# FFN up-projection produces the hidden layer already transposed; ScalarE stages each routed tile's expert w1 for the stationary side; the unit pipeline is shortened by one stage

A Trainium2 kernel in raw Bass, reviewed for correctness before it was run.

## The reference

~~~python
import numpy as np
import jax
import jax.numpy as jnp
def _softmax(x, axis=-1):
    return jax.nn.softmax(x, axis=axis)
def _gelu(x):
    return jax.nn.gelu(x, approximate=True)
def _silu(x):
    return jax.nn.silu(x)
def _sigmoid(x):
    return jax.nn.sigmoid(x)
def _layernorm(x, axis=-1, eps=1e-05):
    m = jnp.mean(x, axis=axis, keepdims=True)
    v = jnp.var(x, axis=axis, keepdims=True)
    return (x - m) / jnp.sqrt(v + eps)
def _scatter_add(tgt, idx, src, axis=0):
    return tgt.at[idx].add(src)
def _segment_sum(src, seg, n):
    return jax.ops.segment_sum(src, seg, n)
kernel_name = 'mk_macaron_d1_jaxref_r8_150ebf'
def setup_inputs(seed: int=0):
    np.random.seed(seed)
    _w = jnp.asarray
    def _L0_attn_setup():
        import jax, jax.numpy as jnp
        import numpy as np
        B, S, E = (2, 512, 128)
        H = 16
        W = 32
        def _chunk3(x):
            prev = jnp.pad(x[:, :-1], ((0, 0), (1, 0), (0, 0), (0, 0), (0, 0)))
            nxt = jnp.pad(x[:, 1:], ((0, 0), (0, 1), (0, 0), (0, 0), (0, 0)))
            return jnp.stack([prev, x, nxt], axis=-1)
        key = jax.random.key(seed)
        ks = jax.random.split(key, 4)
        hs = jax.random.normal(ks[0], (B, S, E), jnp.float32)
        def lin(k):
            kw, kb = jax.random.split(k)
            return (jax.random.normal(kw, (E, E), jnp.float32) * 0.02, jax.random.normal(kb, (E,), jnp.float32) * 0.02)
        Wq, bq = lin(ks[1])
        Wk, bk = lin(ks[2])
        Wv, bv = lin(ks[3])
        return {'hidden_states': hs, 'Wq': Wq, 'bq': bq, 'Wk': Wk, 'bk': bk, 'Wv': Wv, 'bv': bv}
    _L0_attn_in = _L0_attn_setup()
    def _L0_ffn_setup():
        import jax, jax.numpy as jnp
        import numpy as np
        D_MODEL = 128
        N_EXPERTS = 8
        TOP_K = 2
        HIDDEN = 4 * D_MODEL
        key = jax.random.key(seed)
        ks = jax.random.split(key, 6)
        B, S = (2, 256)
        x = jax.random.normal(ks[0], (B, S, D_MODEL), dtype=jnp.float32)
        shared_w1 = jax.random.normal(ks[1], (HIDDEN, D_MODEL), dtype=jnp.float32) * 0.02
        shared_w2 = jax.random.normal(ks[2], (D_MODEL, HIDDEN), dtype=jnp.float32) * 0.02
        experts_w1 = jax.random.normal(ks[3], (N_EXPERTS, HIDDEN, D_MODEL), dtype=jnp.float32) * 0.02
        experts_w2 = jax.random.normal(ks[4], (N_EXPERTS, D_MODEL, HIDDEN), dtype=jnp.float32) * 0.02
        gate_w = jax.random.normal(ks[5], (N_EXPERTS, D_MODEL), dtype=jnp.float32) * 0.02
        return {'x': x, 'shared_w1': shared_w1, 'shared_w2': shared_w2, 'experts_w1': experts_w1, 'experts_w2': experts_w2, 'gate_w': gate_w}
    _L0_ffn_in = _L0_ffn_setup()
    _d = {'L0_attn_hidden_states': _L0_attn_in['hidden_states'], 'L0_attn_Wq': _L0_attn_in['Wq'], 'L0_attn_bq': _L0_attn_in['bq'], 'L0_attn_Wk': _L0_attn_in['Wk'], 'L0_attn_bk': _L0_attn_in['bk'], 'L0_attn_Wv': _L0_attn_in['Wv'], 'L0_attn_bv': _L0_attn_in['bv'], 'L0_ffn_shared_w1': _L0_ffn_in['shared_w1'], 'L0_ffn_shared_w2': _L0_ffn_in['shared_w2'], 'L0_ffn_experts_w1': _L0_ffn_in['experts_w1'], 'L0_ffn_experts_w2': _L0_ffn_in['experts_w2'], 'L0_ffn_gate_w': _L0_ffn_in['gate_w']}
    _x0 = _d['L0_attn_hidden_states']
    _d['L0_attn_hidden_states'] = jax.random.normal(jax.random.fold_in(jax.random.key(seed), 1), (2, 1024, 128), dtype=_x0.dtype)
    del _x0
    return _d
def reference(L0_attn_hidden_states, L0_attn_Wq, L0_attn_bq, L0_attn_Wk, L0_attn_bk, L0_attn_Wv, L0_attn_bv, L0_ffn_shared_w1, L0_ffn_shared_w2, L0_ffn_experts_w1, L0_ffn_experts_w2, L0_ffn_gate_w):
    def _L0_attn_ref(hidden_states, Wq, bq, Wk, bk, Wv, bv):
        import jax, jax.numpy as jnp
        import numpy as np
        B, S, E = (2, 512, 128)
        H = 16
        W = 32
        def _chunk3(x):
            prev = jnp.pad(x[:, :-1], ((0, 0), (1, 0), (0, 0), (0, 0), (0, 0)))
            nxt = jnp.pad(x[:, 1:], ((0, 0), (0, 1), (0, 0), (0, 0), (0, 0)))
            return jnp.stack([prev, x, nxt], axis=-1)
        b, s, e = hidden_states.shape
        h, w = (H, W)
        d = e // h
        nc = s // w
        q = (hidden_states @ Wq.T + bq) * (1.0 / np.sqrt(d))
        k = hidden_states @ Wk.T + bk
        v = hidden_states @ Wv.T + bv
        q = q.reshape(b, s, h, d)
        k = k.reshape(b, s, h, d)
        v = v.reshape(b, s, h, d)
        cq = q.reshape(b, nc, w, h, d)
        ck3 = _chunk3(k.reshape(b, nc, w, h, d))
        scores = jnp.einsum('bcxhd,bcyhde->bcxhey', cq, ck3).reshape(b, s, h, 3 * w)
        ii = jnp.arange(w)[:, None]
        cc = jnp.arange(w + 1)[None, :]
        beg_mask = cc < w - ii
        end_mask = cc >= w - ii
        neg_inf = jnp.array(-jnp.inf, scores.dtype)
        beg = jnp.where(beg_mask[None, :, None, :], neg_inf, scores[:, :w, :, :w + 1])
        scores = scores.at[:, :w, :, :w + 1].set(beg)
        end = jnp.where(end_mask[None, :, None, :], neg_inf, scores[:, s - w:, :, 3 * w - (w + 1):])
        scores = scores.at[:, s - w:, :, 3 * w - (w + 1):].set(end)
        probs = jax.nn.softmax(scores.astype(jnp.float32), axis=-1).astype(hidden_states.dtype)
        cp = probs.reshape(b, nc, w, h, 3, w)
        cv3 = _chunk3(v.reshape(b, nc, w, h, d))
        attn = jnp.einsum('bcwhpd,bcdhep->bcwhe', cp, cv3).reshape(b, s, h, d)
        return attn.reshape(b, s, e)
    def _L0_ffn_ref(x, shared_w1, shared_w2, experts_w1, experts_w2, gate_w):
        import jax, jax.numpy as jnp
        import numpy as np
        D_MODEL = 128
        N_EXPERTS = 8
        TOP_K = 2
        HIDDEN = 4 * D_MODEL
        B, S, D = x.shape
        T = B * S
        x_flat = x.reshape(T, D)
        shared = jnp.einsum('td,dh->th', x_flat, shared_w1.T)
        shared = jnp.einsum('th,hd->td', jax.nn.silu(shared), shared_w2.T)
        gate_logits = x_flat @ gate_w.T
        top_k_gates, top_k_idx = jax.lax.top_k(gate_logits, TOP_K)
        top_k_gates = jax.nn.softmax(top_k_gates, axis=1)
        gates = jnp.zeros((T, N_EXPERTS), dtype=x.dtype)
        gates = gates.at[jnp.arange(T)[:, None], top_k_idx].set(top_k_gates)
        h = jnp.einsum('td,ehd->teh', x_flat, experts_w1)
        expert_out = jnp.einsum('teh,edh->ted', jax.nn.silu(h), experts_w2)
        selected = jnp.einsum('ted,te->td', expert_out, gates)
        return (shared + selected).reshape(B, S, D)
    x = L0_attn_hidden_states
    x = x + 0.5 * _L0_ffn_ref(_layernorm(x, axis=-1), L0_ffn_shared_w1, L0_ffn_shared_w2, L0_ffn_experts_w1, L0_ffn_experts_w2, L0_ffn_gate_w)
    x = x + _L0_attn_ref(_layernorm(x, axis=-1), L0_attn_Wq, L0_attn_bq, L0_attn_Wk, L0_attn_bk, L0_attn_Wv, L0_attn_bv)
    x = x + 0.5 * _L0_ffn_ref(_layernorm(x, axis=-1), L0_ffn_shared_w1, L0_ffn_shared_w2, L0_ffn_experts_w1, L0_ffn_experts_w2, L0_ffn_gate_w)
    return x
_drawn_inputs = setup_inputs
def setup_inputs(seed=0):
    import zlib
    import numpy as np
    out = dict(_drawn_inputs(seed))
    spreads = {}
    factors = {'L0_attn_Wq': 8.0,
     'L0_attn_bq': 26.34,
     'L0_attn_Wk': 8.0,
     'L0_attn_bk': 64.0,
     'L0_attn_bv': 2.703}
    for name, (base, spread) in spreads.items():
        noise = np.random.default_rng([zlib.crc32(name.encode()), seed]).standard_normal(out[name].shape)
        drawn = base * np.exp(spread * noise) if base else spread * noise
        out[name] = jnp.asarray(drawn.astype(out[name].dtype))
    for name, factor in factors.items():
        out[name] = (out[name] * factor).astype(out[name].dtype)
    return out
~~~

## The kernel before

This version passed the check below.

Parts that the change does not touch are left out, as marked.

~~~python
import numpy as np
import concourse.bass as bass
from concourse import mybir
from contextlib import ExitStack
P = 128
B, S, D = 2, 1024, 128
HID, NEXP = 512, 8
SHARED = NEXP
TILES = S // P
KCH = HID // P
SLOT_TILES = (2 * S + NEXP * (P - 1)) // P
ROUTED = B * SLOT_TILES
UNITS = B * TILES + ROUTED
ROUTED0 = [B * TILES, 0]
SHARED0 = [0, ROUTED]
SHARED_BEFORE = [B * TILES, B * TILES]
HEADS, HD, W = 16, 8, 32
CHUNKS = S // W
CPB = P // W
HG = 4
KEYS = 3 * W
VG = W + 1
EPS = 1e-5
MASKED = -1.0e30
_WIDTHS = [("ident", P), ("tri", P), ("ones", P), ("sel", W), ("rep", P), ("beg", KEYS), ("end", KEYS),
           ("qmask", HG), ("gmask", HG), ("dmask", HG), ("rank", NEXP), ("cum", NEXP * NEXP), ("tile_no", SLOT_TILES),
           ("neg_half", TILES)]
CONST = {}
# ... lines 29 to 32 left out
NCONST = _at
def shape_constants():
# ... lines 35 to 51 left out
    put("rank", np.tile(NEXP - np.arange(NEXP), (P, 1)))
    put("cum", np.tile((np.arange(NEXP)[None, :] <= np.arange(NEXP)[:, None]).ravel(), (P, 1)))
    put("tile_no", np.tile(np.arange(SLOT_TILES), (P, 1)))
    put("neg_half", np.full((P, TILES), -0.5))
    return c
def macaron_kernel(nc, x_in, consts, w1t, w2t, gate_wt, wqt, wkt, wvt, bqk, bv_rows, out):
    f32, bf16, i32 = mybir.dt.float32, mybir.dt.bfloat16, mybir.dt.int32
    ALU, ACT, AX = mybir.AluOpType, mybir.ActivationFunctionType, mybir.AxisListType
    ctx = ExitStack()
    with ctx:
        def sb(name, shape, dt=f32):
            return ctx.enter_context(nc.sbuf_tensor(name, shape, dt))
        def sem(name):
            return ctx.enter_context(nc.semaphore(name))
        rows = [nc.dram_tensor(f"expert_rows{b}", (SLOT_TILES * P, D), f32).ap() for b in range(B)]
        yrows = [nc.dram_tensor(f"expert_out{b}", (SLOT_TILES * P, D), f32).ap() for b in range(B)]
        vpad = [nc.dram_tensor(f"v_padded{b}", (S + 2 * W, HG * VG), f32).ap() for b in range(B)]
# ... lines 69 to 95 left out
        rden = sb("rden", [P, TILES])
        gate = sb("gate", [P, B, 2, TILES])
        count = sb("count", [P, NEXP], i32)
        ntile = sb("ntile", [P, NEXP])
# ... lines 100 to 102 left out
        slot = sb("slot", [P, TILES, NEXP])
        slot2 = sb("slot2", [P, 2, TILES, NEXP])
        slotf = sb("slotf", [P, 2, TILES])
        slot_i = sb("slot_i", [P, B, 2, TILES], i32)
        passed = sb("passed", [1, SLOT_TILES, NEXP])
        tile_ef = sb("tile_ef", [1, SLOT_TILES])
        tile_e = sb("tile_e", [1, ROUTED], i32)
        xrow = sb("xrow", [P, 4, D])
        xt = sb("xt", [P, 2, P])
        th = sb("th", [P, 2, HID])
        act = sb("act", [P, 2, HID])
        act_t = sb("act_t", [P, 2, KCH * P])
        yall = sb("yall", [P, ROUTED, D])
        got = sb("got", [P, 2, TILES, D])
        kt = sb("kt", [P, B, HG, S + 2 * W])
        bkg = sb("bkg", [P, HG])
        vsb = sb("vsb", [P, TILES, HG, VG])
        vend = sb("vend", [W, HG, VG])
        vwin = sb("vwin", [KEYS, B, CHUNKS, HG * VG])
        qbd = sb("qbd", [P, 2, P * HG])
        mx = sb("mx", [P, 2, CPB])
# ... lines 124 to 126 left out
        HALF = HG // 2 * CPB
# ... lines 128 to 130 left out
        ps = ctx.enter_context(nc.psum_tensor("ps", [P, 8, 512], f32))
        H_BANK = S_BANK = 0
        TURN_BANK, ROW_BANK, Y_BANK, O_BANK = 2, 3, 4, 4
        Q_BANK = PICK_BANK = 6
        PICK_AT = P
        SIDE_RUN, SIDE_ATTN = (6, 7), (3, 7)
        const_in, w_shared_in, w_in, qkv_in, zeroed = (sem(n) for n in ("const_in", "w_shared_in", "w_in", "qkv_in", "zeroed"))
        x_arrived = [sem(f"x_arrived{b}") for b in range(B)]
        zero_set, preset, bf_ready = sem("zero_set"), sem("preset"), sem("bf_ready")
        dve_step = sem("dve_step")
        vare_ready, rstd_ready, xn_ready = sem("vare_ready"), sem("rstd_ready"), sem("xn_ready")
        half_turned, half_copied = sem("half_turned"), sem("half_copied")
        logits_ready, chosen_ready, pos_ready = sem("logits_ready"), sem("chosen_ready"), sem("pos_ready")
        gap_ready, egap_ready, route_ready = sem("gap_ready"), sem("egap_ready"), sem("route_ready")
        scattered = [sem(f"scattered{b}") for b in range(B)]
        row_in = [sem(f"row_in{i}") for i in range(4)]
        xt_turned, xt_ready, h_ready, th_ready, act_ready = (sem(n) for n in ("xt_turned", "xt_ready", "h_ready", "th_ready", "act_ready"))
        act_turned, act_t_ready, y_ready, y_copied = (sem(n) for n in ("act_turned", "act_t_ready", "y_ready", "y_copied"))
        y_stored = [sem(f"y_stored{b}") for b in range(B)]
        gathered = [sem(f"gathered{t}") for t in range(TILES)]
        k_proj, k_ready, v_proj, v_ready, v_stored, vwin_in = (sem(n) for n in ("k_proj", "k_ready", "v_proj", "v_ready", "v_stored", "vwin_in"))
        q_proj, q_ready, s_ready, mx_ready, cen_ready, prob_ready = (sem(n) for n in ("q_proj", "q_ready", "s_ready", "mx_ready", "cen_ready", "prob_ready"))
        prob_turned, prob_t_ready, o_ready, omix_ready, sel_ready, x2_ready = (sem(n) for n in ("prob_turned", "prob_t_ready", "o_ready", "omix_ready", "sel_ready", "x2_ready"))
        rsum_ready, rmask_ready, bkg_ready = sem("rsum_ready"), sem("rmask_ready"), sem("bkg_ready")
        combined, stored = sem("combined"), sem("stored")
        GROUPS = [(lo, min(lo + 4, SLOT_TILES)) for lo in range(0, SLOT_TILES, 4)]
        V_PAD = 2 * B
        AU = TILES * HG
        R0B0, R0B1, A_B0, A_B1, R1B0, R1B1 = range(6)
        def routed(r, i):
            return ROUTED0[r] <= i < ROUTED0[r] + ROUTED
        def unit_no(r, i):
            return r * UNITS + i
        def routed_no(r, i):
            return r * ROUTED + (i - ROUTED0[r])
        block = ctx.enter_context(nc.Block())
        @block.sync
        def _(sp):
            sp.dma_start(x[:, 0:TILES], x_in[0].rearrange("(t p) d -> p t d", p=P)).then_inc(x_arrived[0], 16)
            sp.dma_start(w1[:, SHARED], w1t[:, SHARED]).then_inc(w_shared_in, 16)
            sp.dma_start(w2[:, SHARED], w2t[:, SHARED]).then_inc(w_shared_in, 16)
            sp.dma_start(x[:, TILES:], x_in[1].rearrange("(t p) d -> p t d", p=P)).then_inc(x_arrived[1], 16)
            sp.dma_start(w1[:, 0:NEXP], w1t[:, 0:NEXP]).then_inc(w_in, 16)
            sp.dma_start(w2[:, 0:NEXP], w2t[:, 0:NEXP]).then_inc(w_in, 16)
            for dst, src in ((wq, wqt), (wk, wkt), (wv, wvt), (bias, bqk), (bv, bv_rows)):
                sp.dma_start(dst[:, :], src).then_inc(qkv_in, 16)
# ... lines 177 to 180 left out
            def load_rows(r, b, lo, n):
                for j in range(n):
# ... lines 183 to 185 left out
                    k = no % 4 if isinstance(lo, int) else (r * ROUTED + b * SLOT_TILES + j) % 4
                    sp.dma_start(xrow[:, k], rows[b][bass.ds((lo + j) * P, P), :]).then_inc(row_in[k], 16)
            def store_y(r, b, lo, n):
                sp.wait_ge(y_copied, lo + (unit_no(r, ROUTED0[r]) + b * SLOT_TILES + n))
                sp.dma_start(yrows[b][bass.ds(lo * P, n * P), :].rearrange("(t p) d -> p t d", p=P),
                             yall[:, bass.ds(lo + b * SLOT_TILES, n), :]).then_inc(y_stored[b], 16)
            def last_stores(r, b, groups):
                for lo, hi in groups:
# ... lines 194 to 224 left out
            for b in range(B):
                for h in range(2):
                    lo, n = h * TILES // 2, TILES // 2
                    sp.wait_ge(y_copied, unit_no(1, SHARED0[1]) + b * TILES + lo + n)
                    sp.dma_start(out[b, lo * P:(lo + n) * P].rearrange("(t p) d -> p t d", p=P),
                                 x[:, b * TILES + lo:b * TILES + lo + n]).then_inc(stored, 16)
            sp.wait_ge(stored, 16 * 2 * B)
        @block.gpsimd
        def _(pool):
# ... lines 234 to 242 left out
            def scatter(f, b):
                pool.wait_ge(route_ready, f * B + b + 1)
                if f == 0:
                    pool.wait_ge(zeroed, 16 * B)
                for t in range(TILES):
                    for k in range(2):
                        pool.indirect_dma_start(
                            out=rows[b], out_offset=bass.IndirectOffsetOnAxis(ap=slot_i[:, b, k, t:t + 1], axis=0),
                            in_=xn[:, b * TILES + t, :], in_offset=None).then_inc(scattered[b], 16)
            def gather(f, b):
                if f * B + b:
                    pool.wait_ge(combined, (f * B + b) * TILES)
                pool.wait_ge(y_stored[b], 16 * len(GROUPS) * (f + 1))
                for t in range(TILES):
                    for k in range(2):
                        pool.indirect_dma_start(
                            out=got[:, k, t, :], out_offset=None, in_=yrows[b],
                            in_offset=bass.IndirectOffsetOnAxis(ap=slot_i[:, b, k, t:t + 1], axis=0)).then_inc(gathered[t], 16)
            norm(R0B0)
            pool.memset(vsb[:, :, :, W:VG], 1.0).then_inc(preset, 1)
# ... lines 263 to 278 left out
        def _(s):
# ... lines 280 to 283 left out
            for b in range(B):
                s.dma_start(rows[b].rearrange("(t p) d -> p t d", p=P),
                            zero[:, :].unsqueeze(1).to_broadcast([P, SLOT_TILES, D])).then_inc(zeroed, 16)
            def copy_halves(n, b, banks):
                for h in range(2):
                    s.wait_ge(half_turned, 2 * n + h + 1)
                    lo = b * TILES + 4 * h
                    s.activation(xnt[:, lo:lo + 4, :].rearrange("p t n -> p (t n)"), ps[:, banks[h], :], ACT.Copy).then_inc(half_copied, 1)
            def exp_gap(r):
                s.wait_ge(gap_ready, r + 1)
                s.activation(egap[:, :], gap[:, :], ACT.Exp).then_inc(egap_ready, 1)
            def keys(b, banks):
                if b == 0:
                    s.wait_ge(preset, 6)
                    s.wait_ge(bkg_ready, 1)
                for h in range(2):
                    s.wait_ge(k_proj, 2 * b + h + 1)
                    for g in range(HG):
                        last = s.activation(kt[:, b, g, W + h * 512:W + (h + 1) * 512], ps[:, banks[h], :], ACT.Identity,
                                            bias=bkg[:, g:g + 1], scale=const("gmask")[:, g:g + 1])
                    last.then_inc(k_ready, 1)
            def copy_act(no, k):
                s.wait_ge(act_turned, no + 1)
                if not isinstance(no, int) or no >= 2:
                    s.wait_ge(y_ready, no - 1)
                s.activation(act_t[:, k, :], ps[:, TURN_BANK, :], ACT.Copy, scale=0.5).then_inc(act_t_ready, 1)
            def tanh(no, k):
                s.wait_ge(h_ready, no + 1)
                if not isinstance(no, int) or no >= 2:
                    s.wait_ge(act_ready, no - 1)
                s.activation(th[:, k, :], ps[:, H_BANK + k, :], ACT.Tanh, scale=0.5).then_inc(th_ready, 1)
            def units(r, lo, hi):
                def unit(i, k):
                    if not (isinstance(i, int) and i < 2):
                        copy_act(i + (unit_no(r, 0) - 2), k)
                    tanh(i + unit_no(r, 0), k)
                while r == 0 and lo < min(4, hi):
                    unit(lo, lo % 2)
                    lo += 1
                if hi - lo >= 6:
                    even = lo + (hi - lo) // 2 * 2
                    with s.Fori(lo, even - 1, 2) as i:
                        for j in range(2):
                            unit(i + j, (lo + j) % 2)
                    lo = even
                for i in range(lo, hi):
                    unit(i, i % 2)
            def drain(r):
                for i in range(UNITS - 2, UNITS):
                    copy_act(unit_no(r, i), i % 2)
            def exp(no, k):
                s.wait_ge(cen_ready, no + 1)
                if not isinstance(no, int) or no >= 2:
                    s.wait_ge(prob_turned, no - 1)
                s.activation(prob[:, k], cen[:, k], ACT.Exp).then_inc(prob_ready, 1)
            def copy_prob(no, k):
                s.wait_ge(prob_turned, no + 1)
                if not isinstance(no, int) or no >= 2:
                    s.wait_ge(o_ready, no - 1)
                s.activation(prob_t[:, k, :], ps[0:KEYS, TURN_BANK, :], ACT.Copy).then_inc(prob_t_ready, 1)
            def attn(b, lo, hi):
                v0 = b * AU
                def unit(v, k):
# ... lines 347 to 352 left out
                if hi - lo >= 6 and lo >= 1:
                    even = lo + (hi - lo) // 2 * 2
                    with s.Fori(lo, even - 1, 2) as v:
                        for j in range(2):
                            unit(v + j, (lo + j) % 2)
                    lo = even
                for v in range(lo, hi):
                    unit(v, v % 2)
            copy_halves(R0B0, 0, SIDE_RUN)
            units(0, 0, 2)
            exp_gap(0)
            units(0, 2, 8)
            copy_halves(R0B1, 1, SIDE_RUN)
            units(0, 8, 10)
            exp_gap(1)
            units(0, 10, 58)
            copy_halves(A_B0, 0, SIDE_RUN)
            units(0, 58, 59)
            keys(0, SIDE_RUN)
            units(0, 59, UNITS)
            drain(0)
            attn(0, 0, 26)
            copy_halves(A_B1, 1, SIDE_ATTN)
            attn(0, 26, 27)
            keys(1, SIDE_ATTN)
            attn(0, 27, AU)
            copy_prob(AU - 1, 1)
            attn(1, 0, 5)
            copy_halves(R1B0, 0, SIDE_ATTN)
            attn(1, 5, 9)
            exp_gap(2)
            attn(1, 9, AU)
            copy_prob(2 * AU - 1, 1)
            units(1, 0, 4)
            copy_halves(R1B1, 1, SIDE_RUN)
            units(1, 4, 6)
            exp_gap(3)
            units(1, 6, UNITS)
            drain(1)
        @block.tensor
        def _(pe):
            def turn_halves(n, b, banks):
                pe.wait_ge(xn_ready, n + 1)
                for h in range(2):
                    for t in range(4):
                        last = pe.transpose(ps[:, banks[h], t * P:(t + 1) * P], xn[:, b * TILES + 4 * h + t, :], ident)
                    last.then_inc(half_turned, 1)
            def logits(n, b, banks):
                pe.wait_ge(half_copied, 2 * n + 2)
                for t in range(TILES):
                    last = pe.matmul(ps[:, banks[0], t * NEXP:(t + 1) * NEXP], xnt[:, b * TILES + t, :], gw[:, :],
                                     start=True, stop=True)
                last.then_inc(logits_ready, 1)
            def ranks(r, banks):
                pe.wait_ge(chosen_ready, r + 1)
# ... lines 408 to 411 left out
                pe.matmul(ps[:, banks[1], 0:(TILES + 1) * NEXP], tri_bf[:, :], chosen[:, :, :].rearrange("p t e -> p (t e)"),
                          start=False, stop=True, skip_group_check=True).then_inc(pos_ready, 1)
            def key_proj(n, b, banks):
                pe.wait_ge(half_copied, 2 * n + 2)
                if b == 0:
                    pe.wait_ge(qkv_in, 16 * 5)
                for h in range(2):
                    lo = b * TILES + 4 * h
                    pe.matmul(ps[:, banks[h], :], wk[:, :], xnt[:, lo:lo + 4, :].rearrange("p t n -> p (t n)"),
                              start=True, stop=True).then_inc(k_proj, 1)
            def value_proj(b, banks):
                for h in range(2):
                    pe.wait_ge(k_ready, 2 * b + h + 1)
                    for t in range(4):
                        last = pe.matmul(ps[:, banks[h], t * P:(t + 1) * P], xnt[:, b * TILES + 4 * h + t, :], wv[:, :],
                                         start=True, stop=True)
                    last.then_inc(v_proj, 1)
            expert = {}
            def turn_rows(r, i):
                no = routed_no(r, i)
                pe.wait_ge(row_in[no % 4], 16 * (no // 4 + 1))
                if no >= 1:
                    pe.wait_ge(xt_ready, no)
                pe.transpose(ps[:, ROW_BANK, 0:P], xrow[:, no % 4, :], ident).then_inc(xt_turned, 1)
                x_at = i - ROUTED0[r]
                expert[i] = pe.value_load(tile_e[0:1, x_at:x_at + 1], min_val=0, max_val=NEXP - 1)
            def up(r, i):
                no = unit_no(r, i)
                if no >= 2:
                    pe.wait_ge(act_ready, no - 1)
                if routed(r, i):
                    pe.wait_ge(xt_ready, routed_no(r, i) + 1)
                    pe.matmul(ps[:, H_BANK + i % 2, :], xt[:, routed_no(r, i) % 2, :],
                              w1[:, bass.ds(expert[i], 1), :].rearrange("p a n -> p (a n)"), start=True, stop=True)\
                      .then_inc(h_ready, 1)
                else:
                    pe.matmul(ps[:, H_BANK + i % 2, :], xnt[:, i - SHARED0[r], :], w1[:, SHARED, :], start=True, stop=True)\
                      .then_inc(h_ready, 1)
            def down(r, i):
                no = unit_no(r, i)
                pe.wait_ge(act_t_ready, no + 1)
                if no >= 2:
                    pe.wait_ge(y_copied, no - 1)
                for c in range(KCH):
                    w = w2[:, bass.ds(expert[i], 1), c, :].rearrange("p a n -> p (a n)") if routed(r, i) else w2[:, SHARED, c, :]
                    last = pe.matmul(ps[:, Y_BANK + i % 2, 0:D], act_t[:, i % 2, c * P:(c + 1) * P], w,
                                     start=(c == 0), stop=(c == KCH - 1))
                last.then_inc(y_ready, 1)
                expert.pop(i, None)
            def turn_act(r, i):
                no = unit_no(r, i)
                pe.wait_ge(act_ready, no + 1)
                if no >= 1:
                    pe.wait_ge(act_t_ready, no)
                for c in range(KCH):
                    last = pe.transpose(ps[:, TURN_BANK, c * P:(c + 1) * P], act[:, i % 2, c * P:(c + 1) * P], ident)
                last.then_inc(act_turned, 1)
            def units(r, lo, hi):
                for i in range(lo, hi):
                    if i < UNITS:
                        up(r, i)
                    if i + 1 < UNITS and routed(r, i + 1):
                        turn_rows(r, i + 1)
                    if i >= 2:
                        down(r, i - 2)
                    if 1 <= i <= UNITS:
                        turn_act(r, i - 1)
            def q_block(b, blk):
                no = b * TILES + blk
                if no:
                    pe.wait_ge(q_ready, no)
                if max(no - 2, b * TILES) > 0:
                    pe.wait_ge(x2_ready, max(no - 2, b * TILES))
                pe.matmul(ps[:, Q_BANK, 0:P], wq[:, :], xnt[:, b * TILES + blk, :], start=True, stop=True).then_inc(q_proj, 1)
            def scores(b, v):
                blk, g, no = v // HG, v % HG, b * AU + v
# ... lines 488 to 491 left out
                for c in range(CPB):
# ... lines 493 to 497 left out
                    if mask:
                        last = pe.matmul(dst, rep, const(mask), start=False, stop=True)
                last.then_inc(s_ready, 1)
            def turn_prob(b, v):
                no = b * AU + v
# ... lines 503 to 505 left out
                for c in range(CPB):
                    last = pe.transpose(ps[0:KEYS, TURN_BANK, c * P:(c + 1) * P], prob[:, v % 2, c, :], ident)
                last.then_inc(prob_turned, 1)
            def mix(b, v):
                blk, g, no = v // HG, v % HG, b * AU + v
# ... lines 511 to 514 left out
                for c in range(CPB):
                    at = ((g % 2) * CPB + c) * VG
                    last = pe.matmul(ps[:, O_BANK + half % 2, at:at + VG], prob_t[:, v % 2, c * P:(c + 1) * P],
                                     vwin[:, b, blk * CPB + c, g * VG:(g + 1) * VG], start=True, stop=True)
                last.then_inc(o_ready, 1)
            def pick(b, blk):
                no = b * TILES + blk
                pe.wait_ge(omix_ready, 2 * no + 2)
                pe.wait_ge(q_ready, min(no + 3, (b + 1) * TILES))
                if no >= 1:
                    pe.wait_ge(x2_ready, no)
                for c in range(CPB):
                    last = pe.matmul(ps[c * W:(c + 1) * W, PICK_BANK, PICK_AT:PICK_AT + D], sel,
                                     omix[:, :, :, :].rearrange("p z (g c) n -> p (z g) c n", c=CPB)[:, :, c, :],
                                     start=True, stop=True)
                last.then_inc(sel_ready, 1)
            def attn(b, lo, hi):
                for v in range(lo, hi):
                    if v < AU:
# ... lines 534 to 550 left out
            turn_halves(R0B1, 1, SIDE_RUN)
            units(0, 7, 8)
            logits(R0B1, 1, SIDE_RUN)
            units(0, 8, 11)
            ranks(1, SIDE_RUN)
            units(0, 11, ROUTED0[0] - 1)
            pe.wait_ge(route_ready, B)
            pe.wait_ge(w_in, 16 * 2)
            units(0, ROUTED0[0] - 1, 57)
            turn_halves(A_B0, 0, SIDE_RUN)
            units(0, 57, 58)
            key_proj(A_B0, 0, SIDE_RUN)
            units(0, 58, 60)
            value_proj(0, SIDE_RUN)
            units(0, 60, UNITS + 2)
            pe.wait_ge(act_t_ready, UNITS)
            pe.wait_ge(y_copied, UNITS)
            pe.wait_ge(v_ready, 2)
            q_block(0, 0)
            attn(0, 0, 2)
            pe.wait_ge(vwin_in, 16 * 3)
            attn(0, 2, 26)
            turn_halves(A_B1, 1, SIDE_ATTN)
            attn(0, 26, 27)
            key_proj(A_B1, 1, SIDE_ATTN)
# ... lines 576 to 589 left out
            pick(1, TILES - 1)
            pe.wait_ge(route_ready, 3)
            pe.wait_ge(x2_ready, B * TILES)
            turn_rows(1, 0)
            units(1, 0, 4)
            turn_halves(R1B1, 1, SIDE_RUN)
            logits(R1B1, 1, SIDE_RUN)
            units(1, 4, 7)
            ranks(3, SIDE_RUN)
            units(1, 7, SLOT_TILES - 1)
            pe.wait_ge(route_ready, 4)
            units(1, SLOT_TILES - 1, UNITS + 2)
        @block.vector
        def _(v):
            steps = [0]
            def step(ins):
                steps[0] += 1
                ins.then_inc(dve_step, 1)
                v.wait_ge(dve_step, steps[0])
            def norm_stats(b):
                for t in range(TILES):
                    last = v.bn_stats(stats[:, t, :], x[:, b * TILES + t, :])
                step(last)
            def norm_var(b):
                for t in range(TILES):
                    last = v.bn_aggr(mv[:, t, :], stats[:, t, :])
                step(last)
                v.tensor_scalar(vare[:, :], mv[:, :, 1], EPS, None, ALU.add).then_inc(vare_ready, 1)
            def norm_apply(n, b):
                v.wait_ge(rstd_ready, n + 1)
                for t in range(TILES):
                    last = v.tensor_scalar(xn[:, b * TILES + t, :], x[:, b * TILES + t, :], mv[:, t, 0:1], rstd[:, t:t + 1],
                                           ALU.subtract, ALU.mult)
                last.then_inc(xn_ready, 1)
            def over_experts(a):
                return a.unsqueeze(2).to_broadcast([P, TILES, NEXP])
            rank = const("rank").unsqueeze(1).to_broadcast([P, TILES, NEXP])
            def choose(k):
# ... lines 628 to 630 left out
                step(v.tensor_reduce(best[:, :], hit[:, :, :], AX.X, ALU.max))
                step(v.tensor_tensor(onehot[:, k], rank, over_experts(best[:, :]), ALU.is_equal))
            def first_choice(r, banks):
                v.wait_ge(logits_ready, r + 1)
                step(v.tensor_copy(logit[:, :, :], ps[:, banks[0], 0:TILES * NEXP].rearrange("p (t e) -> p t e", e=NEXP)))
                choose(0)
            def second_choice():
                step(v.scalar_tensor_tensor(logit[:, :, :], onehot[:, 0], -3.0e38, logit[:, :, :], ALU.mult, ALU.add))
                choose(1)
                v.tensor_tensor(chosen[:, 0:TILES, :], onehot[:, 0], onehot[:, 1], ALU.add).then_inc(chosen_ready, 1)
                v.tensor_tensor(gap[:, :], top[:, 1, :], top[:, 0, :], ALU.subtract).then_inc(gap_ready, 1)
            def gates(r, b):
                v.wait_ge(egap_ready, r + 1)
                step(v.tensor_scalar(rden[:, :], egap[:, :], 1.0, None, ALU.add))
                step(v.reciprocal(rden[:, :], rden[:, :]))
                step(v.tensor_scalar(gate[:, b, 0, :], rden[:, :], 0.5, None, ALU.mult))
                step(v.tensor_tensor(gate[:, b, 1, :], gate[:, b, 0, :], egap[:, :], ALU.mult))
            def expert_tiles(r, b, banks):
                v.wait_ge(pos_ready, r + 1)
                step(v.tensor_scalar(count[:, :], ps[:, banks[1], TILES * NEXP:(TILES + 1) * NEXP], float(P - 1), None, ALU.add))
                step(v.tensor_scalar(count[:, :], count[:, :], P.bit_length() - 1, None, ALU.logical_shift_right))
                step(v.tensor_copy(ntile[:, :], count[:, :]))
                step(v.tensor_tensor(ends8[:, :, :], ntile[:, :].unsqueeze(1).to_broadcast([P, NEXP, NEXP]),
                                     const("cum").rearrange("p (a c) -> p a c", c=NEXP), ALU.mult))
                step(v.tensor_reduce(end_tile[:, :], ends8[:, :, :], AX.X, ALU.add))
                step(v.tensor_tensor(passed[:, :, :], end_tile[0:1, :].unsqueeze(1).to_broadcast([1, SLOT_TILES, NEXP]),
                                     const("tile_no")[0:1, :].unsqueeze(2).to_broadcast([1, SLOT_TILES, NEXP]), ALU.is_le))
                step(v.tensor_reduce(tile_ef[:, :], passed[:, :, :], AX.X, ALU.add))
                step(v.tensor_scalar(tile_e[:, b * SLOT_TILES:(b + 1) * SLOT_TILES], tile_ef[:, :], float(NEXP - 1), None, ALU.min))
            def expert_rows(b, banks):
                pos = ps[:, banks[1], 0:TILES * NEXP].rearrange("p (t e) -> p t e", e=NEXP)
# ... lines 662 to 666 left out
                step(v.tensor_reduce(slotf[:, :, :], slot2[:, :, :, :], AX.X, ALU.add))
                v.tensor_copy(slot_i[:, b, :, :], slotf[:, :, :]).then_inc(route_ready, 1)
            def combine(f, b, t):
                v.wait_ge(gathered[t], 16 * 2 * (f * B + b + 1))
                xs = x[:, b * TILES + t, :]
                step(v.scalar_tensor_tensor(xs, got[:, 0, t, :], gate[:, b, 0, t:t + 1], xs, ALU.mult, ALU.add))
                v.scalar_tensor_tensor(xs, got[:, 1, t, :], gate[:, b, 1, t:t + 1], xs, ALU.mult, ALU.add).then_inc(combined, 1)
                v.wait_ge(combined, (f * B + b) * TILES + t + 1)
            def copy_xt(r, no, k):
                v.wait_ge(xt_turned, no + 1)
                if not isinstance(no, int) or no >= 2:
                    v.wait_ge(h_ready, no - 1 + SHARED_BEFORE[r])
                v.tensor_copy(xt[:, k, :], ps[:, ROW_BANK, 0:P]).then_inc(xt_ready, 1)
            def silu(no, k):
                v.wait_ge(th_ready, no + 1)
                if not isinstance(no, int) or no >= 2:
                    v.wait_ge(act_turned, no - 1)
                v.scalar_tensor_tensor(act[:, k, :], th[:, k, :], 1.0, ps[:, H_BANK + k, :], ALU.add, ALU.mult).then_inc(act_ready, 1)
            def take_y(r, i, k, is_routed):
                v.wait_ge(y_ready, i + (unit_no(r, 0) + 1))
                y = ps[:, Y_BANK + k, 0:D]
                if is_routed:
                    at = i - ROUTED0[r]
                    v.tensor_copy(yall[:, bass.ds(at, 1), :].rearrange("p a n -> p (a n)"), y).then_inc(y_copied, 1)
                else:
                    xs = x[:, i - SHARED0[r], :]
                    if r == 1:
                        v.wait_ge(combined, (2 * B - 1) * TILES + max(0, i - SHARED0[1] - TILES + 1))
                    v.scalar_tensor_tensor(xs, y, 0.5, xs, ALU.mult, ALU.add).then_inc(y_copied, 1)
            def unit(r, i):
                if i + 1 < UNITS and routed(r, i + 1):
                    copy_xt(r, routed_no(r, i + 1), (i + 1) % 2)
                silu(unit_no(r, i), i % 2)
                if i >= 2:
                    take_y(r, i - 2, i % 2, routed(r, i - 2))
            def routed_units(r, lo, hi):
                assert (hi - lo) % 2 == 0 and routed(r, lo - 2) and routed(r, hi)
                with v.Fori(lo, hi - 1, 2) as i:
                    for j in range(2):
                        k = (lo + j) % 2
                        copy_xt(r, i + (routed_no(r, 0) + j + 1), 1 - k)
                        silu(i + (unit_no(r, 0) + j), k)
                        take_y(r, i + (j - 2), k, True)
            def drain(r):
                for i in range(UNITS - 2, UNITS):
                    take_y(r, i, i % 2, routed(r, i))
            qmask = const("qmask").unsqueeze(1).to_broadcast([P, P, HG])
            def values(b, banks):
                for h in range(2):
                    v.wait_ge(v_proj, 2 * b + h + 1)
                    for g in range(HG):
                        last = v.tensor_tensor(vsb[:, 4 * h:4 * h + 4, g, 0:W],
                                               ps[:, banks[h], :].rearrange("p (t g n) -> p t g n", g=HG, n=W)[:, :, g, :],
                                               bv[:, g * W:(g + 1) * W].unsqueeze(1).to_broadcast([P, 4, W]), ALU.add)
                    last.then_inc(v_ready, 1)
            def spread_q(no, ring):
                v.wait_ge(q_proj, no + 1)
                if not isinstance(no, int) or no >= 2:
                    v.wait_ge(s_ready, (no - 1) * HG)
                v.scalar_tensor_tensor(qbd[:, ring, :].rearrange("p (q h) -> p q h", h=HG),
                                       ps[:, Q_BANK, 0:P].unsqueeze(2).to_broadcast([P, P, HG]), bias[:, 0:1],
                                       qmask, ALU.add, ALU.mult).then_inc(q_ready, 1)
            def centre(no, k):
                sc = ps[:, S_BANK + k, 0:CPB * KEYS].rearrange("p (c n) -> p c n", n=KEYS)
# ... lines 731 to 737 left out
            def residual(no):
                v.wait_ge(sel_ready, no + 1)
                xb = x[:, bass.ds(no, 1), :].rearrange("p a n -> p (a n)")
                v.tensor_tensor(xb, ps[:, PICK_BANK, PICK_AT:PICK_AT + D], xb, ALU.add).then_inc(x2_ready, 1)
            def attn_unit(b, blk, g, ring):
                no = blk + b * TILES
# ... lines 744 to 753 left out
            def weigh_half(no, z):
# ... lines 755 to 758 left out
                v.tensor_tensor(rmask[:, z], rsum[:, z, :].unsqueeze(2).to_broadcast([P, HALF, HG]),
                                const("dmask").unsqueeze(1).to_broadcast([P, HALF, HG]), ALU.mult).then_inc(rmask_ready, 1)
                if not isinstance(no, int) or no >= 1:
                    v.wait_ge(sel_ready, no)
                v.wait_ge(rmask_ready, no * 2 + (z + 1))
                v.tensor_tensor(omix[:, z].rearrange("p a (h d) -> p a h d", d=HD),
                                o[:, :, 0:W].rearrange("p a (h d) -> p a h d", d=HD),
                                rmask[:, z].unsqueeze(3).to_broadcast([P, HALF, HG, HD]), ALU.mult).then_inc(omix_ready, 1)
            def attn_blocks(b, lo, hi):
                with v.Fori(lo, hi - 1, 2) as blk:
                    for j in range(2):
# ... lines 770 to 815 left out
            routed_units(0, 18, 46)
            v.wait_ge(y_copied, B * TILES)
            for t in range(TILES):
                unit(0, 46 + t)
# ... lines 820 to 827 left out
            v.wait_ge(qkv_in, 16 * 5)
            v.tensor_scalar(bkg[:, :], const("gmask"), bias[:, 1:2], None, ALU.mult).then_inc(bkg_ready, 1)
            unit(0, 58)
            unit(0, 59)
# ... lines 832 to 910 left out
def kernel(**inputs):
# ... lines 912 to 930 left out
    args = [nc.dram_tensor(k, v.shape, mybir.dt.from_np(v.dtype), kind="ExternalInput").ap() for k, v in arrays.items()]
    out = nc.dram_tensor("out", (B, S, D), mybir.dt.float32, kind="ExternalOutput").ap()
# ... lines 933 to 936 left out
~~~

## The change

The feed-forward units no longer turn the activations on TensorE. The up-projection now runs as four matmuls with w1 chunks stationary and the tokens moving, so the hidden layer lands with hidden units on partitions and feeds the down-projection directly. ScalarE, freed from copying the turned activations, loads each routed tile's expert number and copies that expert's w1 into a two-slot buffer `w1u` one unit ahead. The dropped factor 0.5 moves into the gates and the shared update (0.5 becomes 0.25), and the down-projection follows one unit behind instead of two.

~~~diff
--- before.py
+++ after.py
@@ -108,11 +108,11 @@
         tile_ef = sb("tile_ef", [1, SLOT_TILES])
         tile_e = sb("tile_e", [1, ROUTED], i32)
         xrow = sb("xrow", [P, 4, D])
         xt = sb("xt", [P, 2, P])
-        th = sb("th", [P, 2, HID])
-        act = sb("act", [P, 2, HID])
-        act_t = sb("act_t", [P, 2, KCH * P])
+        th = sb("th", [P, 2, KCH * P])
+        act = sb("act", [P, 2, KCH * P])
+        w1u = sb("w1u", [P, 2, HID])
         yall = sb("yall", [P, ROUTED, D])
         got = sb("got", [P, 2, TILES, D])
         kt = sb("kt", [P, B, HG, S + 2 * W])
         bkg = sb("bkg", [P, HG])
@@ -144,9 +144,9 @@
         gap_ready, egap_ready, route_ready = sem("gap_ready"), sem("egap_ready"), sem("route_ready")
         scattered = [sem(f"scattered{b}") for b in range(B)]
         row_in = [sem(f"row_in{i}") for i in range(4)]
         xt_turned, xt_ready, h_ready, th_ready, act_ready = (sem(n) for n in ("xt_turned", "xt_ready", "h_ready", "th_ready", "act_ready"))
-        act_turned, act_t_ready, y_ready, y_copied = (sem(n) for n in ("act_turned", "act_t_ready", "y_ready", "y_copied"))
+        w1u_ready, y_ready, y_copied = (sem(n) for n in ("w1u_ready", "y_ready", "y_copied"))
         y_stored = [sem(f"y_stored{b}") for b in range(B)]
         gathered = [sem(f"gathered{t}") for t in range(TILES)]
         k_proj, k_ready, v_proj, v_ready, v_stored, vwin_in = (sem(n) for n in ("k_proj", "k_ready", "v_proj", "v_ready", "v_stored", "vwin_in"))
         q_proj, q_ready, s_ready, mx_ready, cen_ready, prob_ready = (sem(n) for n in ("q_proj", "q_ready", "s_ready", "mx_ready", "cen_ready", "prob_ready"))
@@ -301,37 +301,31 @@
                     for g in range(HG):
                         last = s.activation(kt[:, b, g, W + h * 512:W + (h + 1) * 512], ps[:, banks[h], :], ACT.Identity,
                                             bias=bkg[:, g:g + 1], scale=const("gmask")[:, g:g + 1])
                     last.then_inc(k_ready, 1)
-            def copy_act(no, k):
-                s.wait_ge(act_turned, no + 1)
-                if not isinstance(no, int) or no >= 2:
-                    s.wait_ge(y_ready, no - 1)
-                s.activation(act_t[:, k, :], ps[:, TURN_BANK, :], ACT.Copy, scale=0.5).then_inc(act_t_ready, 1)
+            def place_w1(r, i, k):
+                e = s.value_load(tile_e[0:1, bass.ds(i - ROUTED0[r], 1)], min_val=0, max_val=NEXP - 1)
+                no = i + routed_no(r, 0)
+                if not isinstance(i, int) or no >= 2:
+                    s.wait_ge(h_ready, no - 1 + SHARED_BEFORE[r])
+                s.activation(w1u[:, k, :], w1[:, bass.ds(e, 1), :].rearrange("p a n -> p (a n)"), ACT.Copy).then_inc(w1u_ready, 1)
             def tanh(no, k):
                 s.wait_ge(h_ready, no + 1)
                 if not isinstance(no, int) or no >= 2:
                     s.wait_ge(act_ready, no - 1)
                 s.activation(th[:, k, :], ps[:, H_BANK + k, :], ACT.Tanh, scale=0.5).then_inc(th_ready, 1)
             def units(r, lo, hi):
-                def unit(i, k):
-                    if not (isinstance(i, int) and i < 2):
-                        copy_act(i + (unit_no(r, 0) - 2), k)
-                    tanh(i + unit_no(r, 0), k)
-                while r == 0 and lo < min(4, hi):
-                    unit(lo, lo % 2)
-                    lo += 1
-                if hi - lo >= 6:
-                    even = lo + (hi - lo) // 2 * 2
-                    with s.Fori(lo, even - 1, 2) as i:
-                        for j in range(2):
-                            unit(i + j, (lo + j) % 2)
-                    lo = even
                 for i in range(lo, hi):
-                    unit(i, i % 2)
-            def drain(r):
-                for i in range(UNITS - 2, UNITS):
-                    copy_act(unit_no(r, i), i % 2)
+                    unit(r, i, i % 2)
+            def unit(r, i, k):
+                if not isinstance(i, int) or routed(r, i + 1) and i + 1 < UNITS:
+                    place_w1(r, i + 1, 1 - k)
+                tanh(i + unit_no(r, 0), k)
+            def routed_units(r, lo, hi):
+                assert routed(r, lo + 1) and routed(r, hi) and (hi - lo) % 2 == 0
+                with s.Fori(lo, hi - 1, 2) as i:
+                    for j in range(2):
+                        unit(r, i + j, (lo + j) % 2)
             def exp(no, k):
                 s.wait_ge(cen_ready, no + 1)
                 if not isinstance(no, int) or no >= 2:
                     s.wait_ge(prob_turned, no - 1)
@@ -364,14 +358,18 @@
             units(0, 2, 8)
             copy_halves(R0B1, 1, SIDE_RUN)
             units(0, 8, 10)
             exp_gap(1)
-            units(0, 10, 58)
+            units(0, 10, 16)
+            s.wait_ge(route_ready, B)
+            s.wait_ge(w_in, 16 * 2)
+            units(0, 16, 18)
+            routed_units(0, 18, 56)
+            units(0, 56, 58)
             copy_halves(A_B0, 0, SIDE_RUN)
             units(0, 58, 59)
             keys(0, SIDE_RUN)
             units(0, 59, UNITS)
-            drain(0)
             attn(0, 0, 26)
             copy_halves(A_B1, 1, SIDE_ATTN)
             attn(0, 26, 27)
             keys(1, SIDE_ATTN)
@@ -382,14 +380,19 @@
             attn(1, 5, 9)
             exp_gap(2)
             attn(1, 9, AU)
             copy_prob(2 * AU - 1, 1)
+            s.wait_ge(route_ready, 3)
+            place_w1(1, 0, 0)
             units(1, 0, 4)
             copy_halves(R1B1, 1, SIDE_RUN)
             units(1, 4, 6)
             exp_gap(3)
-            units(1, 6, UNITS)
-            drain(1)
+            units(1, 6, 8)
+            routed_units(1, 8, 22)
+            s.wait_ge(route_ready, 4)
+            routed_units(1, 22, 44)
+            units(1, 44, UNITS)
         @block.tensor
         def _(pe):
             def turn_halves(n, b, banks):
                 pe.wait_ge(xn_ready, n + 1)
@@ -440,43 +443,35 @@
                 if no >= 2:
                     pe.wait_ge(act_ready, no - 1)
                 if routed(r, i):
                     pe.wait_ge(xt_ready, routed_no(r, i) + 1)
-                    pe.matmul(ps[:, H_BANK + i % 2, :], xt[:, routed_no(r, i) % 2, :],
-                              w1[:, bass.ds(expert[i], 1), :].rearrange("p a n -> p (a n)"), start=True, stop=True)\
-                      .then_inc(h_ready, 1)
+                    pe.wait_ge(w1u_ready, routed_no(r, i) + 1)
+                    w, rows_t = w1u[:, routed_no(r, i) % 2, :], xt[:, routed_no(r, i) % 2, :]
                 else:
-                    pe.matmul(ps[:, H_BANK + i % 2, :], xnt[:, i - SHARED0[r], :], w1[:, SHARED, :], start=True, stop=True)\
-                      .then_inc(h_ready, 1)
+                    w, rows_t = w1[:, SHARED, :], xnt[:, i - SHARED0[r], :]
+                for c in range(KCH):
+                    last = pe.matmul(ps[:, H_BANK + i % 2, c * P:(c + 1) * P], w[:, c * P:(c + 1) * P], rows_t,
+                                     start=True, stop=True)
+                last.then_inc(h_ready, 1)
             def down(r, i):
                 no = unit_no(r, i)
-                pe.wait_ge(act_t_ready, no + 1)
+                pe.wait_ge(act_ready, no + 1)
                 if no >= 2:
                     pe.wait_ge(y_copied, no - 1)
                 for c in range(KCH):
                     w = w2[:, bass.ds(expert[i], 1), c, :].rearrange("p a n -> p (a n)") if routed(r, i) else w2[:, SHARED, c, :]
-                    last = pe.matmul(ps[:, Y_BANK + i % 2, 0:D], act_t[:, i % 2, c * P:(c + 1) * P], w,
+                    last = pe.matmul(ps[:, Y_BANK + i % 2, 0:D], act[:, i % 2, c * P:(c + 1) * P], w,
                                      start=(c == 0), stop=(c == KCH - 1))
                 last.then_inc(y_ready, 1)
                 expert.pop(i, None)
-            def turn_act(r, i):
-                no = unit_no(r, i)
-                pe.wait_ge(act_ready, no + 1)
-                if no >= 1:
-                    pe.wait_ge(act_t_ready, no)
-                for c in range(KCH):
-                    last = pe.transpose(ps[:, TURN_BANK, c * P:(c + 1) * P], act[:, i % 2, c * P:(c + 1) * P], ident)
-                last.then_inc(act_turned, 1)
             def units(r, lo, hi):
                 for i in range(lo, hi):
                     if i < UNITS:
                         up(r, i)
                     if i + 1 < UNITS and routed(r, i + 1):
                         turn_rows(r, i + 1)
-                    if i >= 2:
-                        down(r, i - 2)
-                    if 1 <= i <= UNITS:
-                        turn_act(r, i - 1)
+                    if i >= 1:
+                        down(r, i - 1)
             def q_block(b, blk):
                 no = b * TILES + blk
                 if no:
                     pe.wait_ge(q_ready, no)
@@ -561,10 +556,10 @@
             units(0, 57, 58)
             key_proj(A_B0, 0, SIDE_RUN)
             units(0, 58, 60)
             value_proj(0, SIDE_RUN)
-            units(0, 60, UNITS + 2)
-            pe.wait_ge(act_t_ready, UNITS)
+            units(0, 60, UNITS + 1)
+            pe.wait_ge(act_ready, UNITS)
             pe.wait_ge(y_copied, UNITS)
             pe.wait_ge(v_ready, 2)
             q_block(0, 0)
             attn(0, 0, 2)
@@ -597,9 +592,9 @@
             units(1, 4, 7)
             ranks(3, SIDE_RUN)
             units(1, 7, SLOT_TILES - 1)
             pe.wait_ge(route_ready, 4)
-            units(1, SLOT_TILES - 1, UNITS + 2)
+            units(1, SLOT_TILES - 1, UNITS + 1)
         @block.vector
         def _(v):
             steps = [0]
             def step(ins):
@@ -642,9 +637,9 @@
             def gates(r, b):
                 v.wait_ge(egap_ready, r + 1)
                 step(v.tensor_scalar(rden[:, :], egap[:, :], 1.0, None, ALU.add))
                 step(v.reciprocal(rden[:, :], rden[:, :]))
-                step(v.tensor_scalar(gate[:, b, 0, :], rden[:, :], 0.5, None, ALU.mult))
+                step(v.tensor_scalar(gate[:, b, 0, :], rden[:, :], 0.25, None, ALU.mult))
                 step(v.tensor_tensor(gate[:, b, 1, :], gate[:, b, 0, :], egap[:, :], ALU.mult))
             def expert_tiles(r, b, banks):
                 v.wait_ge(pos_ready, r + 1)
                 step(v.tensor_scalar(count[:, :], ps[:, banks[1], TILES * NEXP:(TILES + 1) * NEXP], float(P - 1), None, ALU.add))
@@ -679,9 +674,9 @@
                 v.tensor_copy(xt[:, k, :], ps[:, ROW_BANK, 0:P]).then_inc(xt_ready, 1)
             def silu(no, k):
                 v.wait_ge(th_ready, no + 1)
                 if not isinstance(no, int) or no >= 2:
-                    v.wait_ge(act_turned, no - 1)
+                    v.wait_ge(y_ready, no - 1)
                 v.scalar_tensor_tensor(act[:, k, :], th[:, k, :], 1.0, ps[:, H_BANK + k, :], ALU.add, ALU.mult).then_inc(act_ready, 1)
             def take_y(r, i, k, is_routed):
                 v.wait_ge(y_ready, i + (unit_no(r, 0) + 1))
                 y = ps[:, Y_BANK + k, 0:D]
@@ -691,25 +686,25 @@
                 else:
                     xs = x[:, i - SHARED0[r], :]
                     if r == 1:
                         v.wait_ge(combined, (2 * B - 1) * TILES + max(0, i - SHARED0[1] - TILES + 1))
-                    v.scalar_tensor_tensor(xs, y, 0.5, xs, ALU.mult, ALU.add).then_inc(y_copied, 1)
+                    v.scalar_tensor_tensor(xs, y, 0.25, xs, ALU.mult, ALU.add).then_inc(y_copied, 1)
             def unit(r, i):
                 if i + 1 < UNITS and routed(r, i + 1):
                     copy_xt(r, routed_no(r, i + 1), (i + 1) % 2)
                 silu(unit_no(r, i), i % 2)
-                if i >= 2:
-                    take_y(r, i - 2, i % 2, routed(r, i - 2))
+                if i >= 1:
+                    take_y(r, i - 1, (i - 1) % 2, routed(r, i - 1))
             def routed_units(r, lo, hi):
-                assert (hi - lo) % 2 == 0 and routed(r, lo - 2) and routed(r, hi)
+                assert (hi - lo) % 2 == 0 and routed(r, lo - 1) and routed(r, hi)
                 with v.Fori(lo, hi - 1, 2) as i:
                     for j in range(2):
                         k = (lo + j) % 2
                         copy_xt(r, i + (routed_no(r, 0) + j + 1), 1 - k)
                         silu(i + (unit_no(r, 0) + j), k)
-                        take_y(r, i + (j - 2), k, True)
+                        take_y(r, i + (j - 1), 1 - k, True)
             def drain(r):
-                for i in range(UNITS - 2, UNITS):
+                for i in range(UNITS - 1, UNITS):
                     take_y(r, i, i % 2, routed(r, i))
             qmask = const("qmask").unsqueeze(1).to_broadcast([P, P, HG])
             def values(b, banks):
                 for h in range(2):
~~~

## The check

The check is the build for the chip, then a run in the instruction-level simulator with its race detector on. The run must end, and the outputs must be finite and agree with the reference within bounds. The ways it can end:

A. it passes
B. a data race: two accesses to the same memory (SBUF, PSUM or DRAM) that nothing orders, a PSUM bank conflict among them
C. a semaphore race: a wait that different increments can meet, or an increment or clear that is not ordered with a wait and can change what the wait sees
D. deadlock or hang: instructions wait on each other for ever, whether the build finds the cycle, the simulator stops, or the run times out
E. NaN or inf turns up in an output or on the way
F. wrong values: finite, but they differ from the reference by more than the check allows
G. a read of memory that was never written or still holds another tile's data, or an access out of bounds
H. the build refuses the kernel: no space, an operand or instruction that the hardware rules do not allow, or a check of the builder such as low-precision accumulation
I. the chip stops the program with an error

## The review, before the run

**Layout and numerics.** `up` computes `w[:, c*P:(c+1)*P].T @ rows_t`, which is [hidden chunk, tokens]. `down` uses that chunk as the stationary operand against `w2[:, e, c, :]`, with the same hidden index on partitions as the old transposed copy. `act` holds (tanh(h/2)+1)·h = 2·silu(h). The shared factor 0.25 and gate factor 0.25 therefore give the required 0.5. The four matmuls in one bank each start and stop, so clearing the bank's written bits loses no partial sum. Safe.

**`act`, `th`, H banks.** `silu(no)` waits `y_ready >= no-1`, so `down(no-2)` has read that slot. `tanh` and `up` wait `act_ready >= no-1`. Safe.

**Y banks.** `down(i-1)` waits until `take_y(i-3)` is done. `take_y(i-1)` reads bank `1-k`, which matches the parity. Safe.

**`w1u` slots.** `place_w1` for routed number n waits `h_ready >= n-1+16`, which means the up-projection of n-2 is done. At round 1 tile 0, n = 46 gives 61, so unit 60's up is done. There are 46 increments per round and `up` waits for `routed_no + 1`. Safe.

**Loop edges on ScalarE.** The ranges 18–56, 8–22 and 22–44 pass their asserts. Unit 61 of round 0 and unit 45 of round 1 place nothing. Safe.

**Cycles.** PE step i still needs `silu(i-1)`, and DVE step i still needs PE step i, as before. ScalarE's new wait needs only `up(i-1)`. One doubt remains: `take_y` in round 1 waits on `combined` one unit earlier, and part of that DVE schedule is not shown. With combine(1,1,t) right after unit 54+t, it still precedes `take_y(54+t)` in unit 55+t.

**SBUF.** `w1u` replaces `act_t` at the same size.

**Build.** `value_load` on ScalarE with a loop-dependent column is new here. The engine's other dynamic forms resemble ones already in use.

**First routed weight copy: least trust.** ScalarE runs `units(0, 10, 16)` and only then `s.wait_ge(route_ready, B)` and `s.wait_ge(w_in, 16 * 2)`. The unit body places weights one unit ahead: `routed(r, i + 1) and i + 1 < UNITS`. At i = 15, `routed(0, 16)` is true because `ROUTED0[0]` is 16.

So unit 15 calls `place_w1(0, 16, 0)` before both waits. Its routed number is 0, so it has no `h_ready` wait either. It reads `tile_e[0:1, 0:1]` and then `w1[:, e, :]` for a routed expert.

Is the `w1` read ordered some other way? Its writer is SP's `sp.dma_start(w1[:, 0:NEXP], ...).then_inc(w_in, 16)`. The Trainium skill's page on DMA says that only the full completion count shows the data has landed.

- ScalarE's latest waits are tanh(14)'s: `h_ready >= 15` and `act_ready >= 13`. Before those come `gap_ready >= 2` and the `half_turned` waits.
- PE's own `w_in` wait comes after `units(0, 11, ROUTED0[0] - 1)`, that is after unit 14. An `h_ready` of 15 therefore carries nothing about `w_in`.
- Only tanh(15), at `h_ready >= 16`, would carry it, and that runs after the copy.
- No visible DVE or Pool step before that point waits for `w_in`.

The DMA write and the ACT read are therefore unordered, even if simulated time happens to let the load finish first.

The `tile_e[0]` read is probably ordered. Batch 0's `expert_tiles` should precede batch 1's choice on DVE, because `onehot` has a single buffer, and `gap_ready >= 2` covers that.

Round 1 places its waits correctly: `route_ready, 3` precedes `place_w1(1, 0, 0)`, and `route_ready, 4` precedes unit 22, which places tile 23. Round 0 is late by one unit; the waits belong before unit 15.

Chances: A 12%, B 72%, C 1%, D 5%, E 1%, F 1%, G 3%, H 4%, I 1%.

Forecast: B.

## The result

The version failed with a data race.

~~~text
RaceCondition: Single-core race (core 0)
READ(w1) without proper synchronization with prior op WRITE(w1) that updates w_in to 16, but this READ only waited on w_in >= 0. The prior op is SDMA packets on HWDGE queue of SP (qSPDynamicHW) engines 0,1,2,3,4,5,6,7,8,9,10,11,12,13,14,15 (#4 on engine 0).
Prior Instruction I-56 :  SP DMACopy out=[dt.float32@w1_set:[[4608, 128], [1, 4096]]] in=[dt.float32@w1t_set:[[4608, 128], [1, 4096]]] queue=qSPDynamicHW mode=Copy oob_is_err=True cce_op=AluOpType.bypass single_packet=False ant_dge_precooked=True  update:S[w_in]+=16
Current Instruction I-980 : ACT Activation out=[dt.float32@w1u_set:[[1024, 128], [1, 512]]] in=[dt.float32@w1_set:R[Activation_tmp_978][[4608, 128], [1, 512]], 0, 1, 0] func=ActivationFunctionType.Copy  update:S[w1u_ready]++1
~~~

## The repair

A later version passed the same check. Against the failing version:

~~~diff
--- before.py
+++ after.py
@@ -353,22 +353,22 @@
                 for v in range(lo, hi):
                     unit(v, v % 2)
             copy_halves(R0B0, 0, SIDE_RUN)
             units(0, 0, 2)
             exp_gap(0)
             units(0, 2, 8)
             copy_halves(R0B1, 1, SIDE_RUN)
             units(0, 8, 10)
             exp_gap(1)
-            units(0, 10, 16)
+            units(0, 10, 15)
             s.wait_ge(route_ready, B)
             s.wait_ge(w_in, 16 * 2)
-            units(0, 16, 18)
+            units(0, 15, 18)
             routed_units(0, 18, 56)
             units(0, 56, 58)
             copy_halves(A_B0, 0, SIDE_RUN)
             units(0, 58, 59)
             keys(0, SIDE_RUN)
             units(0, 59, UNITS)
             attn(0, 0, 26)
             copy_halves(A_B1, 1, SIDE_ATTN)
             attn(0, 26, 27)
~~~

## Why

**The fault.** ScalarE places weights one unit ahead. For an integer `i` the condition in `unit` is `routed(r, i + 1) and i + 1 < UNITS`, and it leads to `place_w1(r, i + 1, 1 - k)`. In round 0 the routed units start at `ROUTED0[0]`, which is `B * TILES` = 16. The first unit that places anything is therefore i = 15, not i = 16.

The failing version orders ScalarE's work like this:

- `units(0, 10, 16)` runs trips i = 10 to 15.
- `s.wait_ge(route_ready, B)` and `s.wait_ge(w_in, 16 * 2)` come after it.
- `units(0, 16, 18)` follows the waits.

The waits stand in front of unit 16, the first routed unit. The first read of a routed expert's weights is in unit 15.

**Trip 15 in numbers.** `unit(0, 15, 1)` calls `place_w1(0, 16, 0)`. There `no = i + routed_no(r, 0)` is 16 − 16 = 0, so the branch `no >= 2` is not taken and no `h_ready` wait is made. ScalarE loads the expert number from `tile_e[0:1, 0:1]` and copies `w1[:, bass.ds(e, 1), :]` into slot 0 of `w1u`.

No wait that ScalarE has made by then carries `w_in`. The newest `h_ready` wait is tanh(14)'s, for 15. TensorE's own wait for `w_in` comes after `units(0, 11, ROUTED0[0] - 1)`, which is after unit 14. The first `h_ready` count that carries it is 16.

**The message.** The writer it names is SP's load of `w1t` into `w1`, 4096 elements per partition, which is eight experts of 512. That is `sp.dma_start(w1[:, 0:NEXP], w1t[:, 0:NEXP]).then_inc(w_in, 16)`. The reader is an ACT `Copy` from `w1` into `w1u` that "only waited on w_in >= 0". The only `place_w1` call before the `w_in` wait in ScalarE's code is the one in trip 15, so the reported read belongs to that trip. The message says the two are unordered. It does not say that the copied values were wrong.

**The repair.** Two ranges change: `units(0, 10, 15)` before the waits and `units(0, 15, 18)` after them. The waits keep their text, but now stand between units 14 and 15. Unit 14 places nothing, since `routed(0, 15)` is false. Every placement of round 0 now follows both waits.

This is a cure and not a silencing. ScalarE waits for the full 32 of `w_in`, which is reached only when both the w1 and the w2 load have completed. It also adds no cycle with TensorE, which waits for the same two semaphores before its own unit 15. The whole repair consists of these lines, and nothing in it is unrelated.

**What stays open.** The same misplacement put the `tile_e` read in front of `route_ready`. Another wait, `gap_ready`, likely already ordered that read. The reported race is on `w1` alone, and the part of VectorE's schedule that would decide it is among the lines left out. The repair covers the read either way. No run shows the effect of moving the `w_in` wait alone.

## On a chip

The missing order is real and not an artefact of the checker: the Trainium skill's DMA page says that data has landed only once the full completion count has arrived, and ScalarE did not wait for it. If the `w1` load were still in flight at unit 15, the first routed tile could be projected with stale or partial weights and no error. Whether the load would be that late on a chip is not shown.

## The review in hindsight

The review named the line, the trip and the letter. The deciding step was to follow the look-ahead: "At i = 15, `routed(0, 16)` is true because `ROUTED0[0]` is 16", so the placement runs before waits that look well placed for unit 16.

The second step was as necessary. It asked whether another wait carried `w_in` indirectly, and closed that with TensorE's order: an `h_ready` of 15 comes from units up to 14, before TensorE's own `w_in` wait. Without this check the missing direct wait would have been only a suspicion.

Its remark that the waits "belong before unit 15" is what the repair does. Its view that the `tile_e` read is probably ordered was marked as uncertain. No real flaw appears in the deciding argument.

## What to carry to other kernels

When work is moved one step ahead, or onto another engine, find the first trip in which it now reads each input, and put the waits before that trip and not before the trip that uses the result. Give an engine that newly reads a DMA-loaded buffer its own wait for the full completion count, or a semaphore that can be counted back to one. Check the reach of such an indirect wait by the number it waits for: here an `h_ready` of 15 carried nothing about `w_in`, where 16 would have.
